# Step boundaries of the five parts into which the second layer's relation sort and edge scoring are split, with the slot table sizes derived from them

A Trainium2 kernel in raw Bass, reviewed for correctness before it was run.

## The reference

~~~python
import numpy as np
import jax
import jax.numpy as jnp
def _softmax(x, axis=-1):
    return jax.nn.softmax(x, axis=axis)
def _gelu(x):
    return jax.nn.gelu(x, approximate=True)
def _silu(x):
    return jax.nn.silu(x)
def _sigmoid(x):
    return jax.nn.sigmoid(x)
def _layernorm(x, axis=-1, eps=1e-05):
    m = jnp.mean(x, axis=axis, keepdims=True)
    v = jnp.var(x, axis=axis, keepdims=True)
    return (x - m) / jnp.sqrt(v + eps)
def _scatter_add(tgt, idx, src, axis=0):
    return tgt.at[idx].add(src)
def _segment_sum(src, seg, n):
    return jax.ops.segment_sum(src, seg, n)
kernel_name = 'mk_gnn_preln_d2_gnn_r64_f3a61f'
def setup_inputs(seed: int=0):
    np.random.seed(seed)
    _w = jnp.asarray
    def _rec_inputs():
        import jax
        import jax.numpy as jnp
        _gk = jax.random.key(seed)
        x = -5.025e-05 + 0.9999 * jax.random.normal(jax.random.fold_in(_gk, 1), (100000, 64), jnp.float32)
        src = jax.random.randint(jax.random.fold_in(_gk, 2), (50000,), 0, 100000, jnp.int32)
        dst = jnp.minimum((100000 * jax.random.uniform(jax.random.fold_in(_gk, 3), (50000,)) ** 2.0).astype(jnp.int32), 99999)
        _o = jnp.argsort(dst, stable=True)
        src = src[_o]
        dst = dst[_o]
        edge_attr_64 = -2.25437e-05 + 0.999858 * jax.random.normal(jax.random.fold_in(_gk, 12), (50000, 64), jnp.float32)
        edge_type_32 = jax.random.randint(jax.random.fold_in(_gk, 14), (50000,), 0, 32, jnp.int32)
        return (x, src, dst, edge_attr_64, edge_type_32)
    x, src, dst, edge_attr_64, edge_type_32 = _rec_inputs()
    def _L0_gnn_setup():
        import jax, jax.numpy as jnp
        import numpy as np
        N = 15625
        IN, HID, OUT = (64, 128, 64)
        def _gcn_layer(x, W, b, src, dst, n):
            h = x @ W
            deg = jnp.zeros((n,), x.dtype).at[dst].add(1.0) + 1.0
            dinv = jax.lax.rsqrt(deg)
            norm = dinv[src] * dinv[dst]
            agg = jnp.zeros((n, h.shape[1]), h.dtype).at[dst].add(h[src] * norm[:, None])
            return agg + h * (dinv * dinv)[:, None] + b
        key = jax.random.key(seed)
        k1, k2, k3 = jax.random.split(key, 3)
        x = jax.random.normal(k1, (N, IN), jnp.float32)
        i = jnp.arange(N - 1)
        edge_index = jnp.stack([jnp.concatenate([i, i + 1]), jnp.concatenate([i + 1, i])]).astype(jnp.int64)
        W1 = jax.random.normal(k2, (IN, HID), jnp.float32) * (1.0 / np.sqrt(IN))
        b1 = jnp.zeros((HID,), jnp.float32)
        W2 = jax.random.normal(k3, (HID, OUT), jnp.float32) * (1.0 / np.sqrt(HID))
        b2 = jnp.zeros((OUT,), jnp.float32)
        return {'x': x, 'edge_index': edge_index, 'W1': W1, 'b1': b1, 'W2': W2, 'b2': b2}
    _L0_gnn_all = _L0_gnn_setup()
    _L0_gnn_in = {k: v for k, v in _L0_gnn_all.items() if k in ('W1', 'b1', 'W2', 'b2')}
    del _L0_gnn_all
    def _L1_gnn_setup():
        import jax, jax.numpy as jnp
        import numpy as np
        NEG_SLOPE = 0.01
        N, E, D, R = (100000, 15625, 64, 32)
        key = jax.random.key(seed)
        ks = jax.random.split(key, 8)
        return {'nfeat': jax.random.normal(ks[0], (N, D), dtype=jnp.float32), 'efeat': jax.random.normal(ks[1], (E, D), dtype=jnp.float32), 'src': jax.random.randint(ks[2], (E,), 0, N, dtype=jnp.int32), 'dst': jax.random.randint(ks[3], (E,), 0, N, dtype=jnp.int32), 'etype': jax.random.randint(ks[4], (E,), 0, R, dtype=jnp.int32), 'relation_weight': jax.random.normal(ks[5], (R, D, D), dtype=jnp.float32) * 0.05, 'res_w1': jax.random.normal(ks[6], (D, D), dtype=jnp.float32) * 0.05, 'res_w2': jax.random.normal(ks[7], (D, D), dtype=jnp.float32) * 0.05}
    _L1_gnn_all = _L1_gnn_setup()
    _L1_gnn_in = {k: v for k, v in _L1_gnn_all.items() if k in ('relation_weight', 'res_w1', 'res_w2')}
    del _L1_gnn_all
    return {'x': x, 'src': src, 'dst': dst, 'edge_attr_64': edge_attr_64, 'edge_type_32': edge_type_32, 'L0_gnn_W1': _L0_gnn_in['W1'], 'L0_gnn_b1': _L0_gnn_in['b1'], 'L0_gnn_W2': _L0_gnn_in['W2'], 'L0_gnn_b2': _L0_gnn_in['b2'], 'L1_gnn_relation_weight': _L1_gnn_in['relation_weight'], 'L1_gnn_res_w1': _L1_gnn_in['res_w1'], 'L1_gnn_res_w2': _L1_gnn_in['res_w2']}
def reference(x, src, dst, edge_attr_64, edge_type_32, L0_gnn_W1, L0_gnn_b1, L0_gnn_W2, L0_gnn_b2, L1_gnn_relation_weight, L1_gnn_res_w1, L1_gnn_res_w2):
    import jax
    import jax.numpy as jnp
    def _L0_gnn_ref(x, edge_index, W1, b1, W2, b2):
        import jax, jax.numpy as jnp
        import numpy as np
        N = 15625
        IN, HID, OUT = (64, 128, 64)
        def _gcn_layer(x, W, b, src, dst, n):
            h = x @ W
            deg = jnp.zeros((n,), x.dtype).at[dst].add(1.0) + 1.0
            dinv = jax.lax.rsqrt(deg)
            norm = dinv[src] * dinv[dst]
            agg = jnp.zeros((n, h.shape[1]), h.dtype).at[dst].add(h[src] * norm[:, None])
            return agg + h * (dinv * dinv)[:, None] + b
        src, dst = (edge_index[0], edge_index[1])
        n = x.shape[0]
        h = _gcn_layer(x, W1, b1, src, dst, n)
        h = jax.nn.relu(h)
        out = _gcn_layer(h, W2, b2, src, dst, n)
        return out
    def _L1_gnn_ref(nfeat, efeat, src, dst, etype, relation_weight, res_w1, res_w2):
        import jax, jax.numpy as jnp
        import numpy as np
        NEG_SLOPE = 0.01
        N, D = nfeat.shape
        h = nfeat
        h_proj = jnp.einsum('nd,rde->rne', h, relation_weight)
        t_r = h_proj[etype, src]
        h_r = h_proj[etype, dst]
        att = jnp.sum(t_r * jnp.tanh(h_r + efeat), axis=-1)
        seg_max = jax.lax.stop_gradient(jax.ops.segment_max(att, dst, num_segments=N))
        att_exp = jnp.exp(att - seg_max[dst])
        denom = jax.ops.segment_sum(att_exp, dst, num_segments=N)
        a = att_exp / denom[dst]
        msg = h[src] * a[:, None]
        h_nb = jax.ops.segment_sum(msg, dst, num_segments=N)
        out = jax.nn.leaky_relu((h + h_nb) @ res_w1.T, NEG_SLOPE) + jax.nn.leaky_relu(h * h_nb @ res_w2.T, NEG_SLOPE)
        return out
    edge_index = jnp.stack([src, dst])
    h = jnp.maximum(_layernorm(x, axis=-1), 0.0)
    x = x + _L0_gnn_ref(h, edge_index, L0_gnn_W1, L0_gnn_b1, L0_gnn_W2, L0_gnn_b2)
    h = jnp.maximum(_layernorm(x, axis=-1), 0.0)
    x = x + _L1_gnn_ref(h, edge_attr_64, src, dst, edge_type_32, L1_gnn_relation_weight, L1_gnn_res_w1, L1_gnn_res_w2)
    return x
_drawn_inputs = setup_inputs
def setup_inputs(seed=0):
    import zlib
    import numpy as np
    out = dict(_drawn_inputs(seed))
    spreads = {'L0_gnn_b1': (0.0, 0.1), 'L0_gnn_b2': (0.0, 0.1)}
    factors = {}
    for name, (base, spread) in spreads.items():
        noise = np.random.default_rng([zlib.crc32(name.encode()), seed]).standard_normal(out[name].shape)
        drawn = base * np.exp(spread * noise) if base else spread * noise
        out[name] = jnp.asarray(drawn.astype(out[name].dtype))
    for name, factor in factors.items():
        out[name] = (out[name] * factor).astype(out[name].dtype)
    return out
~~~

## The kernel before

This version passed the check below.

Parts that the change does not touch are left out, as marked.

~~~python
import itertools
from contextlib import ExitStack
import concourse.bass as bass
from concourse import mybir
ALU = mybir.AluOpType
ACT = mybir.ActivationFunctionType
AX = mybir.AxisListType
F32 = mybir.dt.float32
F16 = mybir.dt.float16
I32 = mybir.dt.int32
BF16 = mybir.dt.bfloat16
P = 128
N = 100000
E = 50000
D = 64
HID = 128
R = 32
EPS = 1e-5
MM = 512
CB = 16
BROWS = P * CB
NB = -(-N // BROWS)
NPAD = NB * BROWS
BW = CB * D
TAIL_P = (N - (NB - 1) * BROWS) // CB
TAIL_SPLIT = TAIL_P // 16 * 16
TW = D + 2
KN = NB * CB
KE = 392
EFULL = E // KE
ETAIL = E - EFULL * KE
GT = 14
GE = KE // GT
EPAD = P * KE
ESPLIT = 112
GW = GT * D
SC = GT + 1
DW = D + 1
RG = 4
RW = 3 * D
PART_STEPS = (0, 8, 15, 20, 24, 28)
PARTS = len(PART_STEPS) - 1
PART_COLS = [(KE - GT * PART_STEPS[k + 1], KE - GT * PART_STEPS[k]) for k in range(PARTS)]
PART_TILES = [-(-(hi - lo + R - 1) // RG) * RG for lo, hi in PART_COLS]
PART_TILE0 = [sum(PART_TILES[:k]) for k in range(PARTS + 1)]
KS = PART_TILE0[PARTS]
KH = max(PART_TILES)
NJ = KS // RG
PIECES_FREE = [KE - PART_COLS[k][1] for k in range(PARTS)]
KEY_PAD = 1 << 20
SKIP = 1 << 20
SLOT_SKIP = 1 << 24
FAR = 1e30
TINY = 1e-30
OWN = 5
OWN_EARLY = 12
NBR = 10
QX = 5
Q_STEPS = NB + 3
Q_EARLY = 24
SUM2 = 4
SB = 3
ZW = 1668
ZN = KS * RW // ZW
def after(eng, sem, value):
    if value > 0:
        eng.wait_ge(sem, value)
class Steps:
    def __init__(self, eng, sem):
        self.eng, self.sem, self.n = eng, sem, 0
    def did(self, ins):
        ins.then_inc(self.sem, 1)
        self.n += 1
    def wait(self):
        self.eng.wait_ge(self.sem, self.n)
    def do(self, ins):
        self.did(ins)
        self.wait()
def build(nc, x, src, dst, eattr, etype, w1, b1, w2, b2, relw, rw1, rw2, out):
    with ExitStack() as ctx:
        def sb(name, shape, dt=F32):
            return ctx.enter_context(nc.sbuf_tensor(name, shape, dt))
        def sem(name):
            return ctx.enter_context(nc.semaphore(name))
        def ring(name, n=2):
            return [sem(f"{name}_{k}") for k in range(n)]
        def sems(prefix, names):
            return {k: sem(f"{prefix}_{k}") for k in names.split()}
        node_rows = nc.dram_tensor("input_and_place_by_node", (NPAD, TW), F32).ap()
        g1_t = nc.dram_tensor("g1_by_node_and_edge", (NPAD + EPAD, D), F32).ap()
        h_t = nc.dram_tensor("h_by_node_and_edge", (NPAD + EPAD, D), F32).ap()
        xd_t = nc.dram_tensor("x_of_destination", (EPAD, D), F32).ap()
        a_t = nc.dram_tensor("layer_input_of_destination", (EPAD, D), F32).ap()
        x1d_t = nc.dram_tensor("x1_of_destination", (EPAD, D), F32).ap()
        slot_t = nc.dram_tensor("slot_rows", (P * KS + KE, RW), F32).ap()
        ident = sb("ident", [P, P])
        upper = sb("upper", [P, P])
        ones = sb("ones", [P, P])
        spare = sb("spare", [P, 7 * P])
        diag, w1_sb, res_in, fix_two, fix_t, fix_hid = [spare[:, k * P:(k + 1) * P] for k in range(6)]
        first_row = sb("first_row", [P, P])
        carry = sb("carry", [P, P])
        w2_sb = sb("w2_sb", [P, D])
        b1_sb = sb("b1_sb", [P, 1])
        b2_sb = sb("b2_sb", [P, D])
        res_sb = sb("res_sb", [P, P])
        res1_sb = sb("res1_sb", [P, P])
        key = sb("key", [P, KE + 1])
        dsti = sb("dsti", [P, KE + 1], I32)
        dsafe = sb("dsafe", [P, KE], I32)
        src_i = sb("src_i", [P, KE], I32)
        same = sb("same", [P, KE + 1])
        goes_on = sb("goes_on", [P, KE])
        ends = sb("ends", [P, KE])
        dinv_e = sb("dinv_e", [P, KE])
        m_idx = sb("m_idx", [P, KE], I32)
        outi = sb("outi", [P, KE], I32)
        relf = sb("relf", [P, KE])
        pos = sb("pos", [P, KE])
        tmp_a = sb("tmp_a", [P, KE + 1])
        tmp_b = sb("tmp_b", [P, KE + 1])
        hm = sb("hm", [P, KE])
        onesk = sb("onesk", [P, KE])
        cnt = sb("cnt", [P, 6, R])
        cnti = sb("cnti", [P, 2, R], I32)
        lane_i = sb("lane_i", [P, 1], I32)
        lane_no = sb("lane_no", [P, 1])
        rel_no = sb("rel_no", [P, R])
        tile_reli = sb("tile_reli", [1, KS], I32)
        t_stat = sb("t_stat", [P, 2, 5, CB])
        q_stat = sb("q_stat", [P, 2, 5, CB])
        estat = sb("estat", [P, 2, 6, GT])
        fix_s = sb("fix_s", [P, 12])
        fix_i = sb("fix_i", [P, 1], I32)
        head_a = sb("head_a", [P, 1], I32)
        head_m = sb("head_m", [P, 1], I32)
        last_i = sb("last_i", [P, 1], I32)
        last_row = sb("last_row", [P, TW])
        smax = sb("smax", [P, 2])
        last_run = sb("last_run", [P, DW])
        hsum = sb("hsum", [P, DW])
        hs1 = sb("hs1", [P, DW])
        fix_row = sb("fix_row", [P, D])
        fix_x1 = sb("fix_x1", [P, D])
        fix_c = sb("fix_c", [P, D])
        fix_h = sb("fix_h", [P, D])
        fix_g1 = sb("fix_g1", [P, D])
        fix_out = sb("fix_out", [P, D])
        h_last = sb("h_last", [P, D])
        pause = sb("pause", [P, 2])
        arena = sb("arena", [P, KE * D])
        work = sb("work", [P, 17664])
        banks = ctx.enter_context(nc.psum_tensor("banks", [P, 8, MM], F32))
        def part(buffer, at, shape, dt=F32):
            n = 1
            for k in shape:
                n *= k
            words = buffer[:, at:at + (n + 1) // 2] if dt in (F16, BF16) else buffer[:, at:at + n]
            words = words if dt == F32 else words.bitcast(dt)
            if len(shape) == 1:
                return words
            if len(shape) == 2:
                return words.rearrange("p (a b) -> p a b", b=shape[1])
            return words.rearrange("p (a b c) -> p a b c", b=shape[1], c=shape[2])
        tx = part(arena, 0, [3, BW])
        tsq = part(arena, 3 * BW, [BW])
        trows = part(arena, 4 * BW, [2, CB, TW])
        near = [part(arena, k * GT * TW, [GT, TW]) for k in range(6)]
        sum2 = part(arena, 0, [SUM2, GT, D])
        Q0 = 4 * BW + 2 * CB * TW
        iota_h = part(arena, Q0, [KN], F16)
        lo_hot = [part(arena, Q0 + KN // 2 + k * GT * P // 2, [GT, P], F16) for k in range(2)]
        hi_hot = part(arena, Q0 + KN // 2 + GT * P, [4, KN], F16)
        lo_half = part(arena, Q0 + KN // 2 + GT * P + 2 * KN, [KE], F16)
        H0 = Q0 + KN // 2 + GT * P + 2 * KN + KE // 2
        iota_i = part(arena, H0, [KN], I32)
        node_i = part(arena, H0 + KN, [KN], I32)
        node_f = part(arena, H0 + 2 * KN, [KN])
        deg = part(arena, H0 + 3 * KN, [KN])
        incl = part(arena, H0 + 4 * KN, [KN])
        root = part(arena, H0 + 5 * KN, [KN])
        rowsum = part(arena, H0 + 6 * KN, [NB])
        before = part(arena, H0 + 6 * KN + NB, [NB])
        qh0 = part(arena, Q0, [3, BW])
        qat = part(arena, Q0 + 6 * BW, [2, MM])
        qg1 = part(arena, Q0 + 7 * BW, [2, BW])
        SW = D * SC
        ed1 = part(arena, Q0, [2, SW])
        emat = part(arena, Q0 + 2 * SW, [2, SW])
        erun = part(arena, Q0 + 4 * SW, [2, SW])
        E0 = Q0 + 6 * SW
        exd = part(arena, E0, [2, GW])
        esq = part(arena, E0 + 2 * GW, [GW])
        eself = part(arena, E0 + 3 * GW, [GW])
        ea = part(arena, E0 + 4 * GW, [2, GW])
        eat = part(arena, E0 + 6 * GW, [GW])
        ehid = part(arena, E0 + 7 * GW, [2 * GW])
        eg1 = part(arena, E0 + 9 * GW, [2, GW])
        din = part(arena, E0, [2, GW])
        dxd = part(arena, E0 + 2 * GW, [2, GW])
        dx1 = part(arena, E0 + 4 * GW, [2, GW])
        dxc = part(arena, E0 + 6 * GW, [GW])
        dsq = part(arena, E0 + 7 * GW, [GW])
        dh = part(arena, E0 + 8 * GW, [2, GW])
        own = part(work, 0, [OWN, GW])
        near += [part(work, k * GT * TW, [GT, TW]) for k in range(NBR - 6)]
        W0 = OWN * GW
        qhid = part(work, W0, [2, 2 * MM])
        eti = part(work, W0 + 14 * MM, [KE], I32)
        mv = part(work, W0 + 14 * MM + 4 * KE + ZW + 3 * KH, [KN, 2])
        zero = part(work, W0 + 14 * MM + 4 * KE, [ZW])
        Z0 = (NBR - 6) * GT * TW
        qg1_in = part(work, Z0, [2, BW])
        qx = part(work, Z0 + 2 * BW, [QX, BW])
        qsq = part(work, Z0 + (3 + QX) * BW, [BW])
        qh = part(work, Z0 + (4 + QX) * BW, [2, BW])
        qout = part(work, Z0 + (6 + QX) * BW, [2, BW])
        qht = part(arena, E0 + 11 * GW, [2, MM])
        qlk = part(arena, E0 + 11 * GW + 2 * MM, [2, BW])
        slot_score = [part(spare, 0, [PART_TILES[0]]), part(spare, PART_TILES[0], [PART_TILES[1]])]
        S0 = PART_TILES[0] + PART_TILES[1]
        picked = part(spare, S0, [KH], F16)
        lane_hot = part(spare, S0 + KH // 2, [2, 2 * P], BF16)
        L0 = S0 + KH // 2 + 2 * P
        ident_h = part(spare, L0, [P], BF16)
        pieces = part(spare, L0 + P // 2, [3, KH], BF16)
        rest = part(spare, S0 + KH // 2, [KH])
        lanes_t = part(pos, P, [P], BF16)
        tile_no = part(pos, 2 * P, [KH], F16)
        tile_rel = part(tmp_b, 2 * P, [KH], F16)
        perm = part(work, 0, [2, GT, RW])
        rel_sb = part(work, 5376, [R, P])
        slot_w = part(work, 9472, [SB, RG, RW])
        slot_ht = part(work, 11776, [2, MM])
        phd = part(work, 12800, [GW])
        pd1 = part(work, 13696, [SW])
        pmat = part(work, 14656, [SW])
        prun = part(work, 15616, [2, SW])
        slot_z = [part(dsti.bitcast(F32), 0, [RG, D]), part(dinv_e, 0, [RG, D])]
        slot_q = part(tmp_a, 0, [RG, D])
        FW = DW * SC
# ... lines 242 to 281 left out
        T = sems("t", "steps centered square var std h flat")
        t_in, t_out = ring("t_x_loaded", 3), ring("t_rows_stored")
        Q = sems("q", "turned at h relu u g1 added x1 hn scaled hturned ht o os lk out")
        q_in, q_g1, q_h, q_out = ring("q_loaded", 3), ring("q_g1_stored"), ring("q_h_stored"), ring("q_out_stored")
        got, own_kept = ring("rows_gathered", NBR), ring("own_x_stored", OWN)
        OWN_ALL = [16 * GT * len(range(k, GE, OWN)) if k < OWN else 0 for k in range(NBR)]
        NEAR_ALL = [OWN_ALL[k] + 16 * GT * len(range(k, GE, NBR)) for k in range(NBR)]
        SUM2_ALL = [NEAR_ALL[k] + 16 * GT * len(range(k, GE, SUM2)) for k in range(SUM2)]
        placed = sem("places_sent")
        S = sems("e", "centered square var std self mat d1 run place a turned at h relu u g1")
        e_in, e_a, e_g1s = ring("edges_loaded"), ring("e_a_stored"), ring("e_g1_stored")
        zeroed, counted, sort = sem("slots_zeroed"), sem("relations_counted"), sem("sort_steps")
        G = sems("d", "d1 mat run x1 h")
# ... lines 295 to 297 left out
        C = sems("perm", "mat hs run hf")
# ... lines 299 to 306 left out
        N_LOADS = 6 + 9
        ROWS_STORED = [16 * ((NB + 1) // 2), 16 * (NB // 2)]
        OUT_STORED = [16 * ((NB + 1) // 2) + 16, 16 * (NB // 2)]
        EDGE_ROWS = 16 * (GE // 2)
        SENT = 16 * GT * (GE // 2)
        OWN_KEPT = [16 * len(range(k, GE, OWN)) for k in range(OWN)]
# ... lines 313 to 334 left out
        def step_part(s):
            return max(k for k in range(PARTS) if PART_STEPS[k] <= s)
        def part_of(j):
            return max(k for k in range(PARTS) if PART_TILE0[k] <= j * RG)
# ... lines 339 to 342 left out
        def spread_work():
# ... lines 344 to 347 left out
            for s in range(GE + 1):
                room = 32.0 if s < PART_STEPS[-2] else 40.0
                while left and s > PART_STEPS[left[0][0] + 1] or left and s == GE:
                    k, kind, cost, n = left[0]
                    take = min(n - at, max(int(room / cost), 0)) if s < GE else n - at
# ... lines 353 to 361 left out
        def _(dve):
# ... lines 363 to 821 left out
            def sort_next(s, lo, hi, of):
                k = step_part(s) + 1
                if k == PARTS:
                    return
                first, steps = PART_STEPS[k - 1], PART_STEPS[k] - PART_STEPS[k - 1] - 2
                n = s - first - 1
                if n == -1:
# ... lines 829 to 836 left out
            def follow(s):
                n = sum(hi - lo for _, _, lo, hi in work_at[s])
                done = 0
                if s < GE and step_part(s) + 1 < PARTS and s - 1 in PART_STEPS:
                    sort_starts(step_part(s) + 1)
                for kind, k, lo, hi in work_at[s]:
# ... lines 843 to 958 left out
        def _(sp):
# ... lines 960 to 1103 left out
            def load_tiles(s, first):
                for kind, k, lo, hi in work_at[s]:
                    if kind == "score":
                        if lo == 0 and first:
                            for q in range(2):
                                sp.wait_ge(c_sent[q], 16 * GT * len(range(q, PART_STEPS[k + 1], 2)))
                        for j in range(lo, min(lo + SB, hi)) if first else range(lo + SB, hi):
                            load_slots(PART_TILE0[k] // RG + j)
# ... lines 1112 to 1132 left out
        def _(pool):
# ... lines 1134 to 1203 left out
            def get_neighbours(s):
                g = GE - 1 - s
                for k in range(GT):
                    t = g * GT + k
                    (gather_slowly if s - 2 > PART_STEPS[1] else gather)(arena[:, t * D:(t + 1) * D], h_t, m_idx[:, t:t + 1],
                                                                         got[s % 3])
            def send_rows(s):
# ... lines 1211 to 1214 left out
                for k in range(GT):
                    t = g * GT + k
                    (scatter_slowly if s > PART_STEPS[1] else scatter_all)(slot_t, slot_row[:, t:t + 1], perm[:, q, k, :],
                                                                           c_sent[q])
            for s in range(3):
                get_neighbours(s)
            pool.wait_ge(zeroed, 16 * ZN)
            for s in range(GE):
                if s in PART_STEPS:
                    pool.wait_ge(sort, at_step[f"slot rows {step_part(s)}"])
                send_rows(s)
# ... lines 1226 to 1237 left out
        def _(act):
# ... lines 1239 to 1258 left out
            QN = 2 * NB
# ... lines 1260 to 1515 left out
        def _(pe):
# ... lines 1517 to 1536 left out
            QN = 2 * NB
# ... lines 1538 to 1695 left out
            for s in range(GE + 1):
                for kind, k, lo, hi in work_at[s]:
# ... lines 1698 to 1701 left out
                    else:
                        pick_some(k, lo, hi)
                if s < GE and s in PART_STEPS and step_part(s) + 1 < PARTS:
                    after(pe, pick["done"], 2 * sum(hi - lo for w in work_at[:s + 1] for kind, _, lo, hi in w if kind == "pick"))
                    relation_totals(step_part(s) + 1)
# ... lines 1707 to 1744 left out
_INS = ["x", "src", "dst", "edge_attr_64", "edge_type_32", "L0_gnn_W1", "L0_gnn_b1", "L0_gnn_W2", "L0_gnn_b2",
        "L1_gnn_relation_weight", "L1_gnn_res_w1", "L1_gnn_res_w2"]
def kernel(**inputs):
# ... lines 1748 to 1753 left out
    for name in _INS:
        a = _np.ascontiguousarray(inputs[name])
        arrays[f"in_{name}"] = a
        args.append(nc.dram_tensor(f"in_{name}", a.shape, _mybir.dt.from_np(a.dtype), kind="ExternalInput").ap())
    args.append(nc.dram_tensor("result", (N, D), F32, kind="ExternalOutput").ap())
# ... lines 1759 to 1761 left out
~~~

## The change

The second layer handles edges in 28 steps of 14 columns, grouped into parts. Each part is sorted by relation into 128-edge tiles, scattered to `slot_t`, scored per tile and picked back. The change moves the last inner boundary from step 24 to step 25, so the last two parts cover 5 and 3 steps instead of 4 and 4. Less scoring, though more picking, is then left to run after the last step, when there is no edge work to hide it behind.

~~~diff
--- before.py
+++ after.py
@@ -37,9 +37,9 @@
 SC = GT + 1
 DW = D + 1
 RG = 4
 RW = 3 * D
-PART_STEPS = (0, 8, 15, 20, 24, 28)
+PART_STEPS = (0, 8, 15, 20, 25, 28)
 PARTS = len(PART_STEPS) - 1
 PART_COLS = [(KE - GT * PART_STEPS[k + 1], KE - GT * PART_STEPS[k]) for k in range(PARTS)]
 PART_TILES = [-(-(hi - lo + R - 1) // RG) * RG for lo, hi in PART_COLS]
 PART_TILE0 = [sum(PART_TILES[:k]) for k in range(PARTS + 1)]
~~~

## The check

The check is the build for the chip, then a run in the instruction-level simulator with its race detector on. The run must end, and the outputs must be finite and agree with the reference within bounds. The ways it can end:

A. it passes
B. a data race: two accesses to the same memory (SBUF, PSUM or DRAM) that nothing orders, a PSUM bank conflict among them
C. a semaphore race: a wait that different increments can meet, or an increment or clear that is not ordered with a wait and can change what the wait sees
D. deadlock or hang: instructions wait on each other for ever, whether the build finds the cycle, the simulator stops, or the run times out
E. NaN or inf turns up in an output or on the way
F. wrong values: finite, but they differ from the reference by more than the check allows
G. a read of memory that was never written or still holds another tile's data, or an access out of bounds
H. the build refuses the kernel: no space, an operand or instruction that the hardware rules do not allow, or a check of the builder such as low-precision accumulation
I. the chip stops the program with an error

## The review, before the run

**Derived sizes.** The last two parts go from 56 and 56 columns to 70 and 42.
- Before: `PART_TILES` is 144, 132, 104, 88, 88, so `KS` = 556 and `NJ` = 139.
- After: 144, 132, 104, 104, 76, so `KS` = 560 and `NJ` = 140.
- `KH` stays 144.

**Zeroing of the slot table (least trust).** `ZW = 1668` is a literal and `ZN = KS * RW // ZW` rounds down.
- Before: 556·192 = 106752 = 64·1668, exact.
- After: 560·192 = 107520, and 107520 // 1668 is still 64. The 64 stores cover 106752 words per lane and leave 768, which is four slot rows per lane or 512 rows in all.

`pool.wait_ge(zeroed, 16 * ZN)` is still satisfied, so no wait notices the gap. The stores themselves are not shown. Nothing visible adds a remainder store, and `ZN` has the form of a per-lane count of `ZW`-word pieces.

**Are those rows otherwise written?** The scatter writes only slots that hold an edge. The bound `hi - lo + R - 1` is a worst case. The last part holds 42·128 = 5376 edges, about 168 per relation. That is usually two tiles per relation, so about 64 of its 76 tiles are used. With lane-major rows, the gap is global tiles 556 to 559, which are local tiles 72 to 75 and very likely empty. If the stores run flat over the table, the gap is its last 512 rows. It then falls either on those tiles or on most of lane 127, which is the padding lane of partly filled tiles. Either way some slots are neither zeroed nor scattered.

**Are they read?** `load_slots(PART_TILE0[k] // RG + j)` walks the part's groups of four tiles, apparently 19 here, the last being tiles 72 to 75. `slot_w` then receives the simulator's NaN fill. The transposes and relation matmuls carry it into `slot_score`. The pick appears to use one-hot selectors (`lane_hot`, `tile_no`), and NaN times zero is NaN. It can therefore spread beyond the empty tiles to attention scores of real edges and to the result.

If the store code instead splits the flat table by a rearrange with `w=ZW`, or asserts divisibility, the build refuses it first.

**Checked and found safe.**
- Score buffers: they are sized 144 and 132. If parts alternate between them, part 3 (104) fits the second and part 4 (76) the first.
- `picked`, `pieces`, `rest`, `tile_no` and `tile_rel` depend on `KH`, which is unchanged.
- `tile_reli` grows by 16 bytes per partition. The visible allocations come to about 212,068 bytes. The Trainium skill's SBUF page gives roughly 208 KiB usable, 212,992 bytes. This is tight.
- Scatter counts: `16 * GT * len(range(q, PART_STEPS[k + 1], 2))` gives 13 and 12 uses for boundary 25. Boundary 15 already exercised an odd split. Step 26 reuses `perm` half 0, so its increments should follow completion of step 24's scatter.
- `sort_next` for part 4 has 5 − 2 = 3 spreading steps instead of 2. The last part needs no following sort, because `k == PARTS` returns.
- `spread_work` still flushes everything at `s == GE`. The wait of `relation_totals` is computed from the same `work_at`.
- Ring parities change with `NJ`. The visible count formulas use ranges, so this is a small residual risk.
- Numerics: the per-edge arithmetic is unchanged.

**Chances.** A 0.10, B 0.03, C 0.02, D 0.03, E 0.44, F 0.03, G 0.22, H 0.12, I 0.01.

Forecast: E.

## The result

The version produced NaN or inf.

~~~text
NonfiniteError: slot_rows has 98304 nan elements, 100%
~~~

## The repair

A later version passed the same check. Against the failing version:

~~~diff
--- before.py
+++ after.py
@@ -54,19 +54,19 @@
 TINY = 1e-30
 OWN = 5
 OWN_EARLY = 12
 NBR = 10
 QX = 5
 Q_STEPS = NB + 3
 Q_EARLY = 24
 SUM2 = 4
 SB = 3
-ZW = 1668
+ZW = 1680
 ZN = KS * RW // ZW
 def after(eng, sem, value):
     if value > 0:
         eng.wait_ge(sem, value)
 class Steps:
     def __init__(self, eng, sem):
         self.eng, self.sem, self.n = eng, sem, 0
     def did(self, ins):
         ins.then_inc(self.sem, 1)
~~~

## Why

**The fault.** The change edits only `PART_STEPS`, but the size of the slot table follows from it. `PART_TILES` goes from 144, 132, 104, 88, 88 to 144, 132, 104, 104, 76, so `KS` goes from 556 to 560.

The zeroing of that table does not follow. `ZW = 1668` is a literal, and `ZN = KS * RW // ZW` rounds down:
- Before: 556 · 192 = 106752 = 64 · 1668, with nothing left over.
- After: 560 · 192 = 107520, and 107520 // 1668 = 64, which leaves 768 words per lane.

Those 768 words are `RG` · `RW`, one group of four slot rows per lane. Over 128 lanes that is 98304 elements, the number in the message:

`NonfiniteError: slot_rows has 98304 nan elements, 100%`

**The order of events.** `pool.wait_ge(zeroed, 16 * ZN)` waits for `ZN` stores, the same rounded count, so it passes with the gap open. The scatter then writes only slots that hold an edge.

The last part has 42 columns, at most 42 · 128 = 5376 edges. Each of the 32 relations may leave one tile partly filled, so at most 42 + 31 = 73 tiles are used. The rounding to `RG` makes that 76. If tiles are packed from the part's first one, as the bound implies, local tiles 73, 74 and 75 therefore receive no edge on any input. Tile 72 needs the worst case.

The last group, tiles 556 to 559 of the table, is thus not zeroed and, by the fully NaN read, not scattered to in this run. `load_slots(PART_TILE0[k] // RG + j)` still visits it. The DRAM bytes hold the simulator's NaN fill.

The 100% cannot refer to the whole tensor, which has (128 · 560 + 392) · 192 elements. It fits one access of 128 lanes by four slots by 192 words, the size of one `slot_w` buffer. A read of that size that is entirely NaN points to the whole last group.

**The repair.** `ZW = 1680` divides the new size exactly: 107520 = 64 · 1680. `ZN` stays 64, the wait value is unchanged, and the 64 stores now cover all `P * KS` slot rows before any scatter. This cures the cause, since the missing rows are now zeroed and no check is relaxed. `PART_STEPS` keeps its 25.

The edit also lengthens `zero` by 12 words and moves `mv` by the same amount. `mv` now ends at 4480 + 7168 + 1568 + 1680 + 432 + 1568 = 16896, inside the 17664 words of `work`.

**Not settled.** The zeroing stores, the bodies of `load_slots` and of the scatter, and the row order of `slot_t` are not printed. That the reporting read is a `load_slots` DMA is inferred from its size. How far the NaN would have travelled is not shown, because the simulator reported it on `slot_rows` itself.

## On a chip

By the code, the same rows would stay unwritten on a chip, and the load would fetch whatever that DRAM held before. If the pick is one-hot, as the names `lane_hot` and `tile_no` suggest, leftovers whose scores come out finite would be multiplied away, while leftovers whose scores come out NaN or inf could reach the scores of real edges. No page or run shown says what fresh DRAM holds, so the harm is possible and not established.

## The review in hindsight

The forecast was right, and so was the cause. The deciding step was to recompute a hand-set constant against its new dividend: "560·192 = 107520, and 107520 // 1668 is still 64. The 64 stores cover 106752 words per lane and leave 768". The review then noted that the wait is built from the same rounded count and cannot notice.

One place was weaker than the code allowed. It called local tiles 72 to 75 "very likely empty" from an average of 168 edges per relation. The bound 42 + 31 = 73 shows that three of the four are empty on every input. That removes the dependence on how the edges' relations fall, though not on the store and load code that is not printed.

It also kept open a gap that falls "on most of lane 127", which takes lane-major rows together with flat stores. The printed code does not rule that out; the message does, since one group read that is entirely NaN does not fit that layout. The path it described through transposes and one-hot picks was not needed for the failure, since the tool reported the NaN on `slot_rows` itself.

## What to carry to other kernels

When a change moves a tuning tuple, recompute every size derived from it and divide each by the literals that were chosen to fit the old size. A floor division in a count of clearing stores drops the remainder silently, and a wait built from that same count is still satisfied. Compare the slots that are loaded with the slots that are cleared or written: rounding a tile count up to a group size can create slots that no data ever reaches.
